# Complex-gated linear recurrence followed by grouped top-6 mixture of experts

A Trainium2 kernel in Tile, and a series of changes to it. Each change is traced through the code, then its result is given.

For each of the 4 batches the kernel normalizes the tokens, computes gates with TensorE, runs a chunked complex recurrence and adds the result to the input. `route` picks 6 of 32 experts for each token, and GpSimd scatters every token's row into the DRAM table `xg` at 6 places, with the row held in a `row` tile of the two-slot pool `rowp`. `tables` turns the expert counts into 128-row tiles; `pairs` reads two of them at a time, applies the expert weights held in `w_all` and scatters the results into the DRAM table `zz`, whose rows are then summed into the output. Scatters are exempt from automatic dependencies on one another because their rows are distinct, and hand-written `SYNC_DEP` edges make the readers of `xg` and `zz` wait for them. `in_order` links each engine's instructions with `NoSync` edges into the order that `ORDERS` lists.

## The inputs

The reference program's inputs, by name, type and shape:

~~~text
L0_attn_x: float32 [4, 512, 256]
L0_attn_W_in: float32 [256, 256]
L0_attn_b_in: float32 [256]
L0_attn_W_gx: float32 [8, 32, 16]
L0_attn_b_gx: float32 [8, 16]
L0_attn_W_ga: float32 [8, 32, 16]
L0_attn_b_ga: float32 [8, 16]
L0_attn_a_real: float32 [128]
L0_attn_a_imag: float32 [128]
L0_attn_W_out: float32 [256, 256]
L0_attn_b_out: float32 [256]
L0_ffn_gate_w: float32 [32, 256]
L0_ffn_w11: float32 [32, 128, 256]
L0_ffn_w33: float32 [32, 128, 256]
L0_ffn_w22: float32 [32, 256, 128]
L0_ffn_sw1: float32 [256, 256]
L0_ffn_sw2: float32 [256, 256]
L0_ffn_sw3: float32 [256, 256]
~~~

## The kernel

This version passes the check below. Parts that the changes do not touch are left out, as marked.

~~~python
import math
from contextlib import ExitStack
import concourse.bass as bass
import concourse.tile as tile
from concourse import mybir
from concourse.masks import make_identity
from concourse._compat import with_exitstack
F32 = mybir.dt.float32
I32 = mybir.dt.int32
AF = mybir.ActivationFunctionType
ALU = mybir.AluOpType
AX = mybir.AxisListType
ET = mybir.EngineType
PSUM = bass.MemoryType.PSUM
DRAM = bass.MemoryType.DRAM
SYNC_DEP = mybir.DependencyInfo(mybir.DependencyClass.Sync, mybir.DependencyReason.DATA)
P = 128
B, T, D = 4, 512, 256
KC = D // P
E, INTER = 32, 128
NSH = 2
G, TOPK_G, TOPK = 8, 4, 6
EPG = E // G
ROUTE_SCALE = 2.5
NT = T // P
EC = 4
CH = 32
NCH = T // CH
LN_EPS = 1e-5
TWO_PI = 2.0 * math.pi
GUESS = -553813026.0
ROOT_K, ROOT_B, ROOT_C, ROOT_A = 0.6123724357, 1.6064746802, 2.0412414523, 1.875
MAGIC = 1.5 * 2.0**23
C_BIN, C_BGX, C_BGA, C_AR, C_AI, C_BOUT, NVEC = 0, 2, 3, 4, 5, 6, 8
BPG = 4
NG = B // BPG
CAP = BPG * T
ROWS = E * CAP
NTILE = (TOPK * CAP - E) // P + E
NTILE += NTILE % 2
USUAL = 112
W_COL, D_COL, ROW = D, D + E, D + 2 * E
EARLY = 32
assert EARLY <= (TOPK * ((B - 1) * T - P) - E * (P - 1) + P - 1) // P
SOON = 16
assert SOON <= (TOPK * (B - 2) * T - E * (P - 1) + P - 1) // P
FAR = 1048576.0
NR = 8
AHEAD = 4
ORDERS = {
# ... lines 51 to 122 left out
def kernel_body(ctx, tc, x, w_in, w_gx, w_ga, vecs, w_out, gate, w11, w33, w22, sw1, sw3, sw2, out):
    nc = tc.nc
    V, A, PE, GP, SP = nc.vector, nc.scalar, nc.tensor, nc.gpsimd, nc.sync
    marks = []
    def work(name):
        marks.append((len(nc.cur_bb.bb.instructions), name))
    const = ctx.enter_context(tc.tile_pool(name="const", bufs=1))
    wts = ctx.enter_context(tc.tile_pool(name="wts", bufs=1))
    rowp = ctx.enter_context(tc.tile_pool(name="rowp", bufs=2))
    dram = ctx.enter_context(tc.tile_pool(name="dram", bufs=1, space=DRAM))
    tmp = ctx.enter_context(tc.tile_pool(name="tmp", bufs=1))
    small = ctx.enter_context(tc.tile_pool(name="small", bufs=1))
    ps_a = ctx.enter_context(tc.tile_pool(name="ps_a", bufs=2, space=PSUM))
    ps_x = ctx.enter_context(tc.tile_pool(name="ps_x", bufs=2, space=PSUM))
    ps_s = ctx.enter_context(tc.tile_pool(name="ps_s", bufs=2, space=PSUM))
    ps_m = ctx.enter_context(tc.tile_pool(name="ps_m", bufs=1, space=PSUM))
    ps_y = ctx.enter_context(tc.tile_pool(name="ps_y", bufs=1, space=PSUM))
    work("c")
    def load_x(b):
        work(f"i{b}")
        t = tmp.tile([P, KC, T], F32, tag="x", name=f"x_{b}", bufs=2)
        for i in range(2 if b == 0 else 1):
            cut = slice(i * T // 2, (i + 1) * T // 2) if b == 0 else slice(0, T)
            SP.dma_start(out=t[:, :, cut], in_=x[:, b, :, cut])
        work("c")
        return t
    xs = {0: load_x(0)}
    vec = const.tile([P, NVEC], F32, name="vec")
    SP.dma_start(out=vec, in_=vecs)
    win_sb = const.tile([P, KC, D], F32, name="win_sb")
# ... lines 153 to 156 left out
    for name, w in (("wgx_sb", w_gx), ("wga_sb", w_ga)):
        t = const.tile([P, KC, hpk * hj], F32, name=name)
        GP.memset(t, 0.0)
        wv = w.rearrange("(k h) i j -> h i k j", k=KC)
        for h in range(hpk):
            (A if name == "wga_sb" else SP).dma_start(out=t[h * hi : (h + 1) * hi, :, h * hj : (h + 1) * hj], in_=wv[h])
        gws.append(t)
    wgx_sb, wga_sb = gws
    xs[1] = load_x(1)
    wout_sb = const.tile([P, KC, D], F32, name="wout_sb")
    SP.dma_start(out=wout_sb, in_=w_out.rearrange("(k p) m -> p k m", p=P))
    gate_sb = const.tile([P, KC, E], F32, name="gate_sb")
    SP.dma_start(out=gate_sb, in_=gate)
    s1 = wts.tile([P, NSH, KC, INTER], F32, name="s1")
    s3 = wts.tile([P, NSH, KC, INTER], F32, name="s3")
    s2 = wts.tile([P, NSH, D], F32, name="s2")
    for t, s in ((s1, sw1), (s3, sw3), (s2, sw2)):
        SP.dma_start(out=t, in_=s)
    ident = const.tile([P, P], F32, name="ident")
    make_identity(nc, ident)
    ones = const.tile([P, P], F32, name="ones")
    V.memset(ones, 1.0)
    def column(name, value):
        t = const.tile([P, 1], F32, name=name)
        V.memset(t, value)
        return t
    magic, halfpi, one = column("magic", MAGIC), column("halfpi", math.pi / 2), column("one", 1.0)
    keep = const.tile([P, T], F32, name="keep")
    V.memset(keep, 1.0)
    V.memset(keep.rearrange("p (c s) -> p c s", s=CH)[:, :, 0:1], 0.0)
    carry = const.tile([P, B, NCH + 1], F32, name="carry")
    V.memset(carry, 0.0)
    before = const.tile([P, P], F32, name="before")
    GP.affine_select(out=before, in_=ones, pattern=[[1, P]], compare_op=ALU.is_gt, fill=0.0, base=0, channel_multiplier=-1)
    part = const.tile([P, 1], F32, name="part")
    GP.iota(part, pattern=[[0, 1]], base=0, channel_multiplier=1, allow_small_or_imprecise_dtypes=True)
    enums = const.tile([P, B * E], F32, name="enums")
    GP.iota(enums, pattern=[[1, B * E]], base=0, channel_multiplier=0, allow_small_or_imprecise_dtypes=True)
    enum = enums[:, :E]
    modulo = const.tile([P, B, E], F32, name="modulo")
    GP.iota(modulo, pattern=[[0, B], [1, E]], base=0, channel_multiplier=0, allow_small_or_imprecise_dtypes=True)
    left = const.tile([1, NT, E], F32, name="left")
    GP.iota(left, pattern=[[0, NT], [CAP, E]], base=-ROWS, channel_multiplier=0, allow_small_or_imprecise_dtypes=True)
    grp = const.tile([P, NT, G + 8 - TOPK_G], F32, name="grp")
    V.memset(grp, -1.0)
    cand = const.tile([P, NT, E + 8 - TOPK], F32, name="cand")
    V.memset(cand, -100.0)
    xg = dram.tile([ROWS, ROW], F32, name="xg")
    zz = dram.tile([CAP, TOPK, D], F32, name="zz")
    zx = dram.tile([2, B * T, D], F32, name="zx")
    blank = rowp.tile([P, NT, ROW], F32, tag="row", name="blank")[:, 0]
    V.memset(blank, 0.0)
    V.memset(blank[:, D_COL:], FAR)
    work("w")
    fill = SP.dma_start(out=xg.rearrange("(e c) d -> c e d", c=CAP)[:P], in_=blank.unsqueeze(1).to_broadcast([P, E, ROW]))
    puts = []
    sums = []
    def unordered(inst, earlier, key):
        if earlier:
            tc.declare_no_dep(inst.ins, group=key, reason="rows are distinct")
        tc.add_to_no_dep_group(key, inst.ins)
        earlier.append(inst)
    def after(inst, others):
        for o in others:
            tc.add_manual_dep(inst.ins, o.ins.name, SYNC_DEP, reason="rows of a table")
    w_all = wts.tile([P, E * (2 * INTER * KC + D)], F32, name="w_all")
    w13 = w_all[:, : E * KC * 2 * INTER].rearrange("p (w e f) -> p w e f", e=E, w=2)
    w2 = w_all[:, E * KC * 2 * INTER :].rearrange("p (e d) -> p e d", e=E)
    for c in range(E // EC):
# ... lines 226 to 234 left out
    def room(tag, b, name, *n):
        if b % 2 or (tag, b) == ("xn2", B - 1):
            return tmp.tile([P, *n, T], F32, tag=tag, name=f"{name}_{b}")
        return second[tag].rearrange("p (n t) -> p n t", t=T) if n else second[tag]
    work("cc")
    aim = const.tile([P, 1], F32, name="aim")
    V.tensor_scalar(aim, vec[:, C_AI : C_AI + 1], 1.0 / TWO_PI, None, ALU.mult)
    ar = vec[:, C_AR : C_AR + 1]
    sp_u = const.tile([P, 1], F32, name="sp_u")
    V.scalar_tensor_tensor(sp_u, ar, -1.0, ar, ALU.mult, ALU.max)
    A.activation(sp_u, sp_u, AF.Exp, scale=-1.0)
    sp_s = const.tile([P, 1], F32, name="sp_s")
    V.tensor_scalar(sp_s, sp_u, 2.0, None, ALU.add)
    V.reciprocal(sp_s, sp_s)
    V.tensor_mul(sp_s, sp_s, sp_u)
    sp_q = const.tile([P, 1], F32, name="sp_q")
    V.tensor_mul(sp_q, sp_s, sp_s)
    sp_p = const.tile([P, 1], F32, name="sp_p")
# ... lines 253 to 256 left out
    sp_m = const.tile([P, 1], F32, name="sp_m")
    V.tensor_scalar(sp_m, ar, 0.0, None, ALU.max)
    V.scalar_tensor_tensor(sp_m, sp_p, 2.0, sp_m, ALU.mult, ALU.add)
    hlog = const.tile([P, 1], F32, name="hlog")
    V.tensor_scalar(hlog, sp_m, -4.0, None, ALU.mult)
    glog = const.tile([P, 1], F32, name="glog")
    V.tensor_scalar(glog, sp_m, -8.0, None, ALU.mult)
    work("c")
    tokens = const.tile([P, B, NT], F32, name="tokens")
    GP.iota(tokens, pattern=[[TOPK * T, B], [TOPK * (P - 1), NT]], base=-1, channel_multiplier=TOPK,
            allow_small_or_imprecise_dtypes=True)
    ORDER = mybir.DependencyInfo(mybir.DependencyClass.NoSync, mybir.DependencyReason.SCHED_ONLY)
    def inverse_root(dst, v, b, which):
        var = small.tile([P, v.shape[1]], F32, tag=f"var{which}", name=f"var{which}_{b}")
        t = small.tile([P, v.shape[1]], F32, tag=f"nt{which}", name=f"nt{which}_{b}")
        V.tensor_scalar(var, v, LN_EPS, ROOT_K, ALU.add, ALU.mult)
        bits = dst.bitcast(I32)
        V.tensor_scalar(bits, var.bitcast(I32), 1, None, ALU.logical_shift_right)
        V.tensor_scalar(bits, bits, -1.0, GUESS, ALU.mult, ALU.add)
        V.tensor_mul(t, dst, dst)
# ... lines 277 to 282 left out
    def means(src, mv, b, which):
        st = small.tile([P, NT, 6], F32, tag=f"st{which}", name=f"st{which}_{b}")
        for j in range(NT):
            V.bn_stats(st[:, j], src[j])
            V.bn_aggr(mv[:, j], st[:, j])
    def scales(mv, b, which):
        n = mv.shape[1]
        rstd = small.tile([P, n], F32, tag=f"rstd{which}", name=f"rstd{which}_{b}")
        off = small.tile([P, n], F32, tag=f"off{which}", name=f"off{which}_{b}")
        inverse_root(rstd, mv[:, :, 1], b, which)
        V.scalar_tensor_tensor(off, mv[:, :, 0], -1.0, rstd, ALU.mult, ALU.mult)
        return rstd, off
    def normalize(dst, src, rstd, off, j0=0):
        for j in range(NT):
            A.activation(dst[j], src[j], AF.Identity, scale=rstd[:, j0 + j : j0 + j + 1], bias=off[:, j0 + j : j0 + j + 1])
    def to_features(dst, src, b, which):
        for k in range(KC):
            pool, tag = (ps_a, "a") if which == 1 else ((ps_y, "y"), (ps_m, "m"))[k] if b < B - 1 else (ps_x, "x1")
            pt = pool.tile([P, T], F32, tag=tag, name=f"pt{which}_{b}_{k}")
            for j in range(NT):
                PE.transpose(pt[:, j * P : (j + 1) * P], src[j][:, k * P : (k + 1) * P], ident)
            A.copy(dst[:, k], pt)
    def tokens_of(b, mv):
# ... lines 306 to 308 left out
        for q in range(NT // 2):
            pt = (ps_s if b == 1 else ps_a).tile([P, 2, D], F32, tag="gu" if b == 1 else "a", name=f"px_{b}_{q}")
            for i in range(2):
                j = 2 * q + i
                for k in range(KC):
                    PE.transpose(pt[:, i, k * P : (k + 1) * P], xb[:, k, j * P : (j + 1) * P], ident)
                src.append(pt[:, i])
        means(src, mv, b, 1)
        return src
    def biased(b):
        work(f"b{b}")
        for k in range(KC):
            A.activation(xs[b][:, k], xs[b][:, k], AF.Identity, bias=vec[:, C_BOUT + k : C_BOUT + k + 1])
    def gates(b, src, rstd, off, j0):
        work(f"g{b}")
        xnt = tmp.tile([P, NT, D], F32, tag="xnt", name=f"xnt_{b}")
        normalize([xnt[:, j] for j in range(NT)], src, rstd, off, j0)
        xn = tmp.tile([P, KC, T], F32, tag="xn", name=f"xn_{b}")
        to_features(xn, [xnt[:, j] for j in range(NT)], b, 1)
        xh = tmp.tile([P, KC, T], F32, tag="xh", name=f"xh_{b}", bufs=2)
        gx = tmp.tile([P, T], F32, tag="gx", name=f"gx_{b}", bufs=2)
        ga = tmp.tile([P, T], F32, tag="ga", name=f"ga_{b}", bufs=2)
        def inner():
            for m in range(KC):
                ph = ps_a.tile([P, T], F32, tag="a", name=f"ph_{b}_{m}")
                for k in range(KC):
                    PE.matmul(ph, win_sb[:, k, m * P : (m + 1) * P], xn[:, k], start=(k == 0), stop=(k == KC - 1))
                A.activation(xh[:, m], ph, AF.Identity, bias=vec[:, C_BIN + m : C_BIN + m + 1])
        if b:
            inner()
        for i, (g, w, col) in enumerate(((ga, wga_sb, C_BGA), (gx, wgx_sb, C_BGX))):
            pg = ps_a.tile([P, T], F32, tag="a", name=f"pg_{b}_{col}")
            half = w.shape[2]
            for k in range(KC):
                if b:
                    PE.matmul(pg[k * half : (k + 1) * half], w[:, k], xh[:, k], start=True, stop=True)
                else:
                    PE.matmul(pg, wg[:, i, k], xn[:, k], start=(k == 0), stop=(k == KC - 1))
# ... lines 347 to 354 left out
    def gate_weights():
        work("c")
        wt = tmp.tile([P, KC, D], F32, tag="v", name="w_in_t")
        pt = ps_m.tile([P, KC, D], F32, tag="m", name="pw")
# ... lines 359 to 362 left out
        pw = ps_y.tile([P, 2, KC, P], F32, tag="y", name="pwg")
        pb = ps_x.tile([P, 2], F32, tag="x1", name="pbg")
        half = hpk * hj
        for i, w in enumerate((wga_sb, wgx_sb)):
            for m in range(KC):
                for k in range(KC):
                    PE.matmul(pw[:, i, k, m * half : (m + 1) * half], wt[:, m, k * P : (k + 1) * P], w[:, m], start=True, stop=True)
                PE.matmul(pb[m * half : (m + 1) * half, i : i + 1], w[:, m], vec[:, C_BIN + m : C_BIN + m + 1], start=True, stop=True)
        wg = tmp.tile([P, 2, KC, P], F32, tag="w", name="w_gates")
        bg = const.tile([P, 2], F32, name="b_gates")
# ... lines 373 to 376 left out
    def two(v):
        return v.unsqueeze(1).to_broadcast([P, 2, T])
    def angles(b, ga, u, p):
        work(f"a{b}")
        def t512(tag):
            return room(tag, b, tag)
        def sincos(s, c, turns, sign):
            A.activation(c, turns, AF.Abs)
            A.activation(c, c, AF.Sin, scale=-TWO_PI, bias=halfpi)
            A.activation(s, turns, AF.Sin, scale=sign * TWO_PI)
# ... lines 387 to 393 left out
        ck = small.tile([P, NCH], F32, tag="ck", name=f"ck_{b}")
        cs = small.tile([P, NCH], F32, tag="cs", name=f"cs_{b}")
# ... lines 396 to 403 left out
        sphi = tmp.tile([P, T], F32, tag="sphi", name=f"sphi_{b}", bufs=2)
        cphi = tmp.tile([P, T], F32, tag="cphi", name=f"cphi_{b}", bufs=2)
        sincos(sphi, cphi, ph, 1.0)
        V.scalar_tensor_tensor(u, p, 1.0, u, ALU.add, ALU.mult)
        mag = ga
        A.activation(mag, u, AF.Identity, bias=one)
        n = p
        V.scalar_tensor_tensor(n, u, 2.0, u, ALU.add, ALU.mult)
# ... lines 412 to 428 left out
    def turned(b, xh, gx, sphi, cphi):
        work(f"f{b}")
        V.tensor_mul(xh, xh, two(gx))
        v = room("v", b, "v", 2)
        y = room("y", b, "y", 2)
        V.tensor_mul(v, xh, two(cphi))
        V.tensor_mul(y[:, 0], xh[:, 1], sphi)
        V.scalar_tensor_tensor(y[:, 1], xh[:, 0], -1.0, sphi, ALU.mult, ALU.mult)
        V.tensor_add(y, y, v)
        return y, v
    def scans(b, y, v, w, mag, sphi, cphi):
# ... lines 440 to 449 left out
        V.tensor_mul(hc, g, two(cphi))
        last = b == B - 1
        V.tensor_mul(hs[:, 1 if last else 0], g[:, 0], sphi)
        V.scalar_tensor_tensor(hs[:, 0 if last else 1], g[:, 1], -1.0, sphi, ALU.mult, ALU.mult)
        if last:
            V.tensor_add(hc, hc, hs)
        return hc, hs
    counts = [const.tile([P, E], F32, name=f"count_{b}") for b in range(B + 1)]
    V.memset(counts[0], 0.0)
    sure = const.tile([P, E], F32, name="sure")
    def scores(b, xn2):
        pl = (ps_m if b < B - 1 else ps_x).tile([P, NT, E], F32, tag="m" if b < B - 1 else "x1", name=f"pl_{b}")
        for t in range(NT):
            for k in range(KC):
                PE.matmul(pl[:, t], xn2[:, k, t * P : (t + 1) * P], gate_sb[:, k], start=(k == 0), stop=(k == KC - 1))
        sc = small.tile([P, NT, E], F32, tag="sc", name=f"sc_{b}")
        A.activation(sc, pl, AF.Sigmoid)
        return sc
    def route(b, sc, row):
        work(f"r{b}")
        def sm(tag, *shape, dt=F32):
            return small.tile([P, *shape], dt, tag=tag, name=f"{tag}_{b}")
# ... lines 472 to 492 left out
        sel = sm("sel", NT, E)
        V.tensor_scalar(sel, crep[:, :, :E], -2.0, None, ALU.is_equal)
        pr = (ps_m if b < B - 1 else ps_x).tile([P, NT, E], F32, tag="m" if b < B - 1 else "x1", name=f"pr_{b}")
        PE.matmul(pr, ones[:1], left, start=True, stop=False)
        PE.matmul(pr, ones, counts[b].unsqueeze(1).to_broadcast([P, NT, E]), start=False, stop=False)
        for t in range(NT - 1):
            PE.matmul(pr[:, t + 1 :], ones, sel[:, t : t + 1].to_broadcast([P, NT - 1 - t, E]), start=False, stop=False)
        PE.matmul(pr, before, sel, start=False, stop=True)
        w = sc
        V.reciprocal(den, den)
# ... lines 503 to 512 left out
        pos = rowp.tile([P, NT, 8], I32, tag="pos", name=f"pos_{b}")
        V.tensor_scalar(pos, tv, -1.0, float(ROWS), ALU.mult, ALU.add)
        for t in range(NT):
            for k in range(TOPK):
                i = GP.indirect_dma_start(
                    out=xg[:, :], out_offset=bass.IndirectOffsetOnAxis(ap=pos[:, t, k : k + 1], axis=0),
                    in_=row[:, t], in_offset=None, bounds_check=ROWS - 1, oob_is_err=False)
                unordered(i, puts, "puts")
                if b == B - 1 or (b, t) == (B - 2, NT - 1):
                    tc.add_to_no_dep_group("last", i.ins)
                if b >= B - 2:
                    tc.add_to_no_dep_group("two", i.ins)
                after(i, [fill])
        more = sm("more", E)
        if b == B - 2:
            V.tensor_reduce(more, sel[:, : NT - 1].rearrange("p t e -> p e t"), AX.X, ALU.add)
            V.tensor_tensor(sure, counts[b], more, ALU.add)
        V.tensor_reduce(more, sel.rearrange("p t e -> p e t"), AX.X, ALU.add)
        V.tensor_tensor(counts[b + 1], counts[b], more, ALU.add)
    def attend(b, hc, hs, mv):
        work(f"t{b}")
        xb = xs.pop(b)
        x1 = [ps_x.tile([P, 2, D], F32, tag="x1", name=f"x1_{b}_{q}") for q in range(NT // 2)]
# ... lines 536 to 540 left out
        for j in range(NT):
            cut = slice(j * P, (j + 1) * P)
            PE.matmul(outs[j], hc[:, 0, cut], wout_sb[:, 0], start=False, stop=False)
            last = b == B - 1
            PE.matmul(outs[j], hc[:, 1, cut], wout_sb[:, 1], start=False, stop=last and j % 2 == 1)
            if not last:
                PE.matmul(outs[j], hs[:, 0, cut], wout_sb[:, 1], start=False, stop=False)
                PE.matmul(outs[j], hs[:, 1, cut], wout_sb[:, 0], start=False, stop=(j % 2 == 1))
        means(outs, mv, b, 2)
        return x1, outs
    def scored(b, x1, outs, rstd, off):
        work(f"t{b}")
        row = rowp.tile([P, NT, ROW], F32, tag="row", name=f"row_{b}")
# ... lines 554 to 558 left out
        o = tmp.tile([P, NT, D], F32, tag="xnt", name=f"xs_{b}")
# ... lines 560 to 563 left out
    def shared(b, xn2):
        work(f"h{b}")
        a = tmp.tile([P, NSH, T], F32, tag="xn" if b < B - 1 else "y", name=f"sa_{b}")
        for i in range(NSH):
            pool, tag = (ps_s, "gu") if b < B - 1 else (ps_a, "a")
            pg = pool.tile([P, T], F32, tag=tag, name=f"sg_{b}_{i}")
            pu = pool.tile([P, T], F32, tag=tag, name=f"su_{b}_{i}")
# ... lines 571 to 575 left out
        o = tmp.tile([P, NT, D], F32, tag="xnt" if b < B - 1 else "v", name=f"so_{b}")
        for q in range(NT // 2):
            py = (ps_s if b < B - 1 else ps_x).tile([P, 2, D], F32, tag="gu" if b < B - 1 else "x1", name=f"sy_{b}_{q}")
# ... lines 579 to 585 left out
    def total(b, c, up):
        pc = ps_a.tile([P, E], F32, tag="a", name=f"pc_{b}")
        PE.matmul(pc, ones, c, start=True, stop=True)
        n = None
        if b == B:
            n = const.tile([P, E], F32, name="tn")
            V.tensor_copy(n, pc)
        nt = const.tile([P, E], F32, name=f"tiles_{b}")
        V.tensor_scalar(nt, pc, 1.0 / P, half if up else -half, ALU.mult, ALU.add)
        V.tensor_scalar(nt, nt, MAGIC, MAGIC, ALU.add, ALU.subtract)
        return nt, n
    def tables(early, done, ends, n):
        name = "e" if early else "l"
        S = len(ends)
        L = S * E
        def sm(tag, *shape, dt=F32):
            return const.tile([P, *shape], dt, name=tag + name)
        def st(tag):
            return small.tile([P, B, E], F32, tag=tag, name=tag + name)[:, :S]
        def flat(t):
            return t.rearrange("p s e -> p (s e)")
        prev, nt, cum, base = st("tprev"), st("tnt"), st("tcum"), st("tbase")
        at = done
        for i, m in enumerate(ends):
            if at is None:
                V.memset(prev[:, i], 0.0)
                V.tensor_copy(nt[:, i], m)
            else:
                V.tensor_copy(prev[:, i], at)
                V.tensor_tensor(nt[:, i], m, at, ALU.subtract)
            at = m
        V.tensor_tensor_scan(flat(cum), ones[:, :L], flat(nt), 0.0, ALU.mult, ALU.add)
        V.tensor_sub(base, cum, nt)
        if early:
            room_ = st("ttake")
            V.tensor_scalar(room_, base, -1.0, float(EARLY), ALU.mult, ALU.add)
            V.scalar_tensor_tensor(room_, room_, 0.0, nt, ALU.max, ALU.min)
            done = sm("taken", E)
            V.tensor_reduce(done, room_.rearrange("p s e -> p e s"), AX.X, ALU.add)
        V.tensor_sub(base, base, prev)
        le, ec, ex = st("ttake"), sm("tec", 1), sm("tex", 1)
        V.tensor_scalar(flat(le), flat(cum), part, 0.0, ALU.is_le, ALU.add, accum_out=ec)
        V.tensor_scalar(ec, ec, float(L - 1), None, ALU.min)
        jk, bt, off, col = st("ttake"), sm("tbt", 1), sm("toff", 1), sm("tcol", 3)
        V.scalar_tensor_tensor(flat(jk), enums[:, :L], ec, flat(base), ALU.is_equal, ALU.mult, accum_out=bt)
        V.scalar_tensor_tensor(flat(jk), enums[:, :L], ec, flat(modulo[:, :S]), ALU.is_equal, ALU.mult, accum_out=ex)
        V.tensor_sub(off, part, bt)
        V.tensor_copy(col[:, 0:1], ex)
# ... lines 634 to 636 left out
        else:
            V.tensor_scalar(off, off, float(P), None, ALU.mult)
            nn, lim = sm("tnn", 1), sm("tlim", 1)
            V.scalar_tensor_tensor(jk[:, 0], enum, ex, n, ALU.is_equal, ALU.mult, accum_out=nn)
# ... lines 641 to 645 left out
        pt = ps_a.tile([P, P], F32, tag="a", name="ptt" + name)
        PE.transpose(pt[:nc_], col[:, :nc_], ident)
        W = EARLY if early else P
        reg = const.tile([2, W], I32, name="treg" + name)
        V.tensor_copy(reg, pt[:2, :W])
        dg = tmp.tile([P, 2, P], F32, tag="th" if early else "w", name="tdg" + name)
        for i in range(nc_ - 1):
            V.tensor_scalar(dg[:, i], ident, col[:, 2 * i : 2 * i + 1], None, ALU.mult)
        pb = ps_a.tile([P, 2, P], F32, tag="a", name="pb" + name)
        PE.matmul(pb[:, : nc_ - 1], ones, dg[:, : nc_ - 1], start=True, stop=True)
        et, had = sm("tet", W), sm("thad", W)
        V.tensor_copy(et, pb[:, 0, :W])
# ... lines 658 to 666 left out
    def moments(which, b, n):
        return small.tile([P, n, 2], F32, tag=f"mv{which}", name=f"mv{which}_{b}")
    def first_half(b):
        if b not in xs:
            xs[b] = load_x(b)
        mv = moments(1, b, NT)
        src = tokens_of(b, mv)
        made = gates(b, src, *scales(mv, b, 1), 0)
        biased(b)
        return made
# ... lines 677 to 702 left out
    for b in range(1, B):
        work(f"n{b}")
        ends.append(total(b, counts[b], True)[0])
        if b == 2:
            two_rows = total("f", counts[b], False)[0]
# ... lines 708 to 710 left out
    upto = const.tile([P, E], F32, name="upto")
    V.tensor_tensor(upto, ends[0], two_rows, ALU.min)
    early, taken = tables(True, None, [upto, two_rows, full], None)
    mv = moments(2, B - 1, NT)
    x1, outs = attend(B - 1, *h, mv)
# ... lines 716 to 722 left out
    work("nl")
    last, n = total(B, counts[B], True)
    for m in ends[:2]:
        V.tensor_tensor(m, m, taken, ALU.max)
    late, _ = tables(False, taken, ends + [last], n)
    def again(tag, bufs, name, *shape):
        t = tmp.tile([P, *shape], F32, tag=tag, name=name, bufs=bufs)
        return t if len(shape) == 1 else t.rearrange("p a b -> p (a b)")
    def part_of(t, i, *shape):
        n = math.prod(shape)
        names = "abc"[: len(shape)]
        return t[:, i * n : (i + 1) * n].rearrange(f"p ({' '.join(names)}) -> p {' '.join(names)}", **dict(zip(names, shape)))
# ... lines 735 to 738 left out
    b_w = [again(tag, bufs, "b_w" + tag, T) for tag, bufs in (("ph", 1), ("gx", 2), ("ga", 2), ("sphi", 2), ("cphi", 2))]
    b_w.append(again("x", 2, "b_wx", KC, T)[:, :T])
    b_xt = [part_of(b_sphi, 0, 2, KC, P), part_of(b_cphi, 0, 2, KC, P)]
    b_silu = [part_of(b_gx, i, 2, P) for i in range(2)]
# ... lines 743 to 746 left out
    def of(t):
        return (early, t) if t < EARLY else (late, t - EARLY)
    def number(t, which, engine, most):
        c, i = divmod(t, NR)
        if (c, which) not in regs:
            (reg, _, _, _), t0 = of(c * NR)
            loads, regs[c, which] = nc.values_load_multi_w_load_instructions(
                reg[which % 2 : which % 2 + 1, t0 : t0 + NR], engines=[engine], min_val=0, max_val=most,
                skip_runtime_bounds_check_because="both are clamped where they are computed")
            for i0 in loads if used[which] else ():
                tc.add_manual_dep(i0.ins, used[which][max(0, len(used[which]) - 3)], ORDER, reason="few registers")
        return regs[c, which][i]
    st = {}
    def read(p):
        work(f"l{p}")
        st[p] = [b_rows[p % AHEAD]]
        for i in range(2):
            d = SP.dma_start(out=st[p][0][:, i], in_=xg[bass.ds(number(2 * p + i, 1, ET.SP, ROWS - P), P), :])
            if 2 * p + i < EARLY:
                tc.declare_no_dep(d.ins, group="two" if 2 * p + i < SOON else "last", reason="the rows of these tiles were written before")
                after(d, puts[: second_last if 2 * p + i < SOON else first])
            else:
                after(d, puts)
            used[1].append(d.ins.name)
    def spread(p):
        work(f"x{p}")
        rows = st[p][0]
        (_, et, had, _), t0 = of(2 * p)
        more = p > 5 and p % 2
        pt = (ps_a if more else ps_m).tile([P, 2, KC, P], F32, tag="a" if more else "m", name=f"pxt_{p}")
        for i in range(2):
# ... lines 778 to 781 left out
        oh = small.tile([P, 2, E], F32, tag="oh", name=f"oh_{p}", bufs=2)
        ee = et[:, t0 : t0 + 2].unsqueeze(2).to_broadcast([P, 2, E])
        V.tensor_tensor(oh, enum.unsqueeze(1).to_broadcast([P, 2, E]), ee, ALU.is_equal)
        pick = small.tile([P, 2, 2, E], F32, tag="pick", name=f"pick_{p}", bufs=2)
        V.tensor_tensor(pick, rows[:, :, D:].rearrange("p i (w e) -> p i w e", e=E),
                        oh.unsqueeze(2).to_broadcast([P, 2, 2, E]), ALU.mult)
        cd = small.tile([P, 2, 2], F32, tag="cd", name=f"cd_{p}", bufs=4)
        V.tensor_reduce(cd, pick, AX.X, ALU.add)
        place = small.tile([P, 2], I32, tag="place", name=f"place_{p}", bufs=12)
        V.tensor_tensor(place, cd[:, :, 1], had[:, t0 : t0 + 2], ALU.add)
        st[p] = [xt, cd, place]
    def weights(p):
        work(f"k{p}")
        for i in range(2):
            e = number(2 * p + i, 2, ET.DVE, E - 1)
            c = V.tensor_copy(b_w[(2 * p + i) % len(b_w)].rearrange("p w k i -> p w (k i)"),
                              w13[:, :, bass.ds(e, 1)].rearrange("p w o f -> p w (o f)"))
            used[2].append(c.ins.name)
    def up(p):
        work(f"u{p}")
        xt, cd, place = st[p]
        gu = ps_s.tile([P, 2, 2, P], F32, tag="gu", name=f"gu_{p}")
# ... lines 804 to 813 left out
    def down(p):
        work(f"d{p}")
        a, cd, place = st.pop(p)
        more = p % 2
        py = (ps_x if more else ps_y).tile([P, 2, D], F32, tag="x1" if more else "y", name=f"y_{p}")
        for i in range(2):
            e = number(2 * p + i, 0, ET.PE, E - 1)
            m = PE.matmul(py[:, i], a[:, i], w2[:, bass.ds(e, 1)].rearrange("p o d -> p (o d)"), start=True, stop=True)
            used[0].append(m.ins.name)
        y = part_of(b_y[p % len(b_y)], 0, 2, D)
        for i in range(2):
            A.activation(y[:, i], py[:, i], AF.Copy, scale=cd[:, i, 0:1])
        for i in range(2):
            s = GP.indirect_dma_start(
                out=zz.rearrange("t k d -> (t k) d"), out_offset=bass.IndirectOffsetOnAxis(ap=place[:, i : i + 1], axis=0),
                in_=y[:, i], in_offset=None, bounds_check=TOPK * CAP - 1, oob_is_err=False)
            unordered(s, sums, "sums")
            tc.declare_no_dep(s.ins, group="parts", reason="the rows of these tokens were written before")
    z_a, z_b = ([again(tag, 1, "z_" + tag, 4 * D) for tag in tags] for tags in (("v", "w"), ("y", "xn2")))
    o_t = again("xh", 2, "o_t", KC, T).rearrange("p (k t) -> p k t", k=KC)
    def pairs(p0, p1, beside={}):
        for p in range(p0, min(p0 + AHEAD, p1)):
            read(p)
        for p in range(p0, p1 + 2):
            if p < p1:
                weights(p)
                spread(p)
            if p + AHEAD < p1:
                read(p + AHEAD)
            if p0 <= p - 1 < p1:
                up(p - 1)
            if p0 <= p - 2 < p1:
                down(p - 2)
            for act, n in beside.get(p, ()):
                act(n)
    DONE = [(TOPK * (b + 1) * T + E * (P - 1)) // P for b in range(B - 1)]
    DONE = [max(n + n % 2, 2 * E) for n in DONE]
    def halves(n):
        return [part_of(t[n % 2], 0, 4, D) for t in (z_a, z_b)]
    def part_read(n, name=None):
        work(name or f"m{n}")
        za, zb = halves(n)
        key = f"after{n}"
        for i in sums[DONE[n // NT] :]:
            tc.add_to_no_dep_group(key, i.ins)
        at = slice(n * P, (n + 1) * P)
        for d in (SP.dma_start(out=za, in_=zz[at, :4]), SP.dma_start(out=zb[:, :2], in_=zz[at, 4:])):
            if len(sums) > DONE[n // NT]:
                tc.declare_no_dep(d.ins, group=key, reason="the rows of these tokens were written before")
            after(d, sums[: DONE[n // NT]])
            tc.add_to_no_dep_group("parts", d.ins)
        SP.dma_start(out=zb[:, 2:], in_=zx[:, at].rearrange("i p d -> p i d"))
    def part_sum(n, name=None):
        work(name or f"e{n}")
# ... lines 868 to 872 left out
        pt = ps_a.tile([P, KC, P], F32, tag="a", name=f"pz_{n}")
# ... lines 874 to 876 left out
        if j == NT - 1:
            SP.dma_start(out=out[:, b], in_=o_t)
    base = (B - 1) * T
    rest = []
    def rest_read(_):
        work("y0")
        for i in range(2):
            t = rowp.tile([P, NT, ROW], F32, tag="row", name=f"rest_{i}")[:, :, :D]
            SP.dma_start(out=t, in_=zx[i, base:].rearrange("(j p) d -> p j d", p=P))
            rest.append(t)
        V.tensor_add(rest[0], rest[0], rest[1])
    LAG, beside = 9, {}
    early_parts = 2 * NT
    for n in range(early_parts):
        b, j = divmod(n, NT)
        at = DONE[b] // 2 + LAG + 2 * j
        beside.setdefault(at, []).append((part_read, n))
        beside.setdefault(min(at + 3, USUAL // 2 + 1), []).append((part_sum, n))
    for n in range(early_parts, early_parts + NT, 2):
        beside[USUAL // 2 + 1] += [(part_read, n), (part_read, n + 1), (part_sum, n), (part_sum, n + 1)]
    beside[USUAL // 2 - LAG].append((rest_read, 0))
    pairs(0, USUAL // 2, beside)
    def in_order():
        program = nc.cur_bb.bb.instructions
        queue = {}
        for (k, name), (end, _) in zip(marks, marks[1:] + [(len(program), "")]):
            for i in program[k:end]:
                queue.setdefault((i.engine, name), []).append(i)
        for engine, order in ORDERS.items():
            last = None
            for item in order.split():
                name, _, n = item.partition(":")
                for i in [queue[engine, name].pop(0) for _ in range(int(n or 1))]:
                    if last is not None:
                        tc.add_manual_dep(i, last.name, ORDER, reason="the engine's order")
                    last = i
    in_order()
    more = nc.values_load(late[3], min_val=0, max_val=NTILE - EARLY, skip_runtime_bounds_check_because="so many are left")
    used = {0: [], 1: [], 2: []}
    with tc.If(more > USUAL - EARLY):
        pairs(USUAL // 2, NTILE // 2)
    work("z")
    half = TOPK // 2
    zs = part_of(w_all, 0, NT, TOPK, D)
    behind = {}
    def queued(engine, inst):
        if engine in behind:
            tc.add_manual_dep(inst.ins, behind[engine].ins.name, ORDER, reason="the queue's order")
        behind[engine] = inst
    for j, h in ((0, None), (1, None), (2, None), (3, 0), (3, 1)):
        engine = (SP, A)[j % 2 if h is None else h]
        cut = slice(0, TOPK) if h is None else slice(h * half, (h + 1) * half)
        d = engine.dma_start(out=zs[:, j, cut], in_=zz[base + j * P : base + (j + 1) * P, cut])
        after(d, sums)
        queued(engine, d)
    o = again("xn", 1, "o_last", KC, T).rearrange("p (k t) -> p k t", k=KC)
    for j in range(NT):
        z = zs[:, j]
        pt = ps_a.tile([P, KC, P], F32, tag="a", name=f"pl_{j}")
        if j < NT - 1:
            V.tensor_tensor(z[:, :half], z[:, :half], z[:, half:], ALU.add)
            V.tensor_tensor(z[:, 0], z[:, 0], z[:, 1], ALU.add)
            V.tensor_tensor(z[:, 0], z[:, 0], z[:, 2], ALU.add)
            parts = [rest[0][:, j], z[:, 0]]
        else:
            V.tensor_tensor(z[:, 0], z[:, 0], z[:, 1], ALU.add)
            V.tensor_tensor(z[:, 0], z[:, 0], z[:, 2], ALU.add)
            V.tensor_tensor(z[:, 3], z[:, 3], z[:, 4], ALU.add)
            parts = [rest[0][:, j], z[:, 0], z[:, 5], z[:, 3]]
        for i, t in enumerate(parts):
            for k in range(KC):
# ... lines 948 to 952 left out
def kernel(**inputs):
    import numpy as np
    import concourse.bacc as bacc
    from concourse.bass_utils import run_bass_kernel_spmd
    def get(name):
        return np.asarray(inputs[name])
    def attn(name):
        return get("L0_attn_" + name)
    def up(w):
        return w.reshape(-1, INTER, KC, P).transpose(3, 0, 2, 1)
    cols = [attn("b_in").reshape(2, P), attn("b_gx").reshape(1, P), attn("b_ga").reshape(1, P),
            attn("a_real").reshape(1, P), attn("a_imag").reshape(1, P), attn("b_out").reshape(2, P)]
    args = {
# ... lines 966 to 970 left out
        "w_out": attn("W_out"),
        "gate": get("L0_ffn_gate_w").reshape(E, KC, P).transpose(2, 1, 0),
        "w11": up(get("L0_ffn_w11")),
        "w33": up(get("L0_ffn_w33")),
        "w22": get("L0_ffn_w22").transpose(2, 0, 1),
        "sw1": up(get("L0_ffn_sw1")),
        "sw3": up(get("L0_ffn_sw3")),
        "sw2": get("L0_ffn_sw2").reshape(D, NSH, INTER).transpose(2, 1, 0),
    }
    nc = bacc.Bacc("TRN2", target_bir_lowering=False, num_devices=1)
    arrays, aps = {}, []
    for name, a in args.items():
        a = np.ascontiguousarray(a)
        arrays[f"in_{name}_dram"] = a
        aps.append(nc.dram_tensor(f"in_{name}_dram", a.shape, mybir.dt.from_np(a.dtype), kind="ExternalInput").ap())
    aps.append(nc.dram_tensor("out_dram", (P, B, KC, T), F32, kind="ExternalOutput").ap())
# ... lines 987 to 992 left out
~~~

## The check

Each version is built for the chip and then run in the instruction-level simulator with its race detector on. The run must end, and the outputs must be finite and agree with the reference within bounds. A version can fail by a data race (a PSUM bank conflict among them), a semaphore race, a deadlock, NaN or inf, wrong values, a read of memory that it has not written, or a refusal by the build. The simulator fills memory that was never written with NaN and refuses most reads of bytes that still belong to an earlier tile. Tile gives a tile its slot at its first write; tiles of one tag take their slots in the order in which the code first writes them, while other ready work may be reordered; a deadlock over slots is found when the kernel is built.

## Change 1, to the kernel above

~~~diff
--- before.py
+++ after.py
@@ -216,6 +216,8 @@
             tc.declare_no_dep(inst.ins, group=key, reason="rows are distinct")
         tc.add_to_no_dep_group(key, inst.ins)
         earlier.append(inst)
+    still = const.tile([1, 256], mybir.dt.bfloat16, name="still")
+    scatters = set()
     def after(inst, others):
         for o in others:
             tc.add_manual_dep(inst.ins, o.ins.name, SYNC_DEP, reason="rows of a table")
@@ -454,6 +456,7 @@
         if last:
             V.tensor_add(hc, hc, hs)
         return hc, hs
+    idle = const.tile([1, 256], mybir.dt.bfloat16, name="idle")
     counts = [const.tile([P, E], F32, name=f"count_{b}") for b in range(B + 1)]
     V.memset(counts[0], 0.0)
     sure = const.tile([P, E], F32, name="sure")
@@ -523,6 +526,7 @@
                 if b >= B - 2:
                     tc.add_to_no_dep_group("two", i.ins)
                 after(i, [fill])
+                scatters.add(i.ins.name)
         more = sm("more", E)
         if b == B - 2:
             V.tensor_reduce(more, sel[:, : NT - 1].rearrange("p t e -> p e t"), AX.X, ALU.add)
@@ -828,6 +832,7 @@
                 out=zz.rearrange("t k d -> (t k) d"), out_offset=bass.IndirectOffsetOnAxis(ap=place[:, i : i + 1], axis=0),
                 in_=y[:, i], in_offset=None, bounds_check=TOPK * CAP - 1, oob_is_err=False)
             unordered(s, sums, "sums")
+            scatters.add(s.ins.name)
             tc.declare_no_dep(s.ins, group="parts", reason="the rows of these tokens were written before")
     z_a, z_b = ([again(tag, 1, "z_" + tag, 4 * D) for tag in tags] for tags in (("v", "w"), ("y", "xn2")))
     o_t = again("xh", 2, "o_t", KC, T).rearrange("p (k t) -> p k t", k=KC)
@@ -910,6 +915,9 @@
                     if last is not None:
                         tc.add_manual_dep(i, last.name, ORDER, reason="the engine's order")
                     last = i
+                    if i.name in scatters:
+                        last = GP.memset(still, 0.0).ins
+                        tc.add_manual_dep(last, i.name, ORDER, reason="scatters at a distance")
     in_order()
     more = nc.values_load(late[3], min_val=0, max_val=NTILE - EARLY, skip_runtime_bounds_check_because="so many are left")
     used = {0: [], 1: [], 2: []}
~~~

The change records scatter names in `scatters`, lets `in_order` issue a GpSimd memset of `still` behind each recorded scatter in the chain, and allocates an unused tile `idle`. Two things are to be checked: whether instructions traced earlier can be scheduled behind memsets traced inside `in_order`, and whether the dependencies among the writes of `still` agree with that chain.

The loop that fills `queue` ends before the first `GP.memset(still, 0.0)`, and its last slice stops at a `len(program)` taken earlier, so no memset enters `queue` and `pop(0)` takes what it took without them. A memset has two predecessors: its scatter, through `tc.add_manual_dep(last, i.name, ORDER, ...)`, and the previous memset. The next chained instruction then hangs on `last`, the memset. An edge from a scatter to its successor has become two edges through a node that nothing outside the chain feeds. No circle arises, and the memset needs no slot but that of `still`, so it is ready once its scatter is placed, although it is traced late.

The writes of `still` carry no `declare_no_dep`, so each depends automatically on the one before and gets a wait. The race detector needs that wait: the Trainium skill's GPSIMD page says that a Pool instruction's completion does not hold back the next one. The memsets are traced while the chain is walked, so both orders agree. `idle` is never written and takes no slot.

Verdict: it passes the check.

Result: the version passed the check.

## Change 2, to the kernel above

~~~diff
--- before.py
+++ after.py
@@ -216,6 +216,15 @@
             tc.declare_no_dep(inst.ins, group=key, reason="rows are distinct")
         tc.add_to_no_dep_group(key, inst.ins)
         earlier.append(inst)
+    pauses = {}
+    breaks = []
+    def pause(inst):
+        m = GP.memset(idle, 0.0)
+        if breaks:
+            tc.declare_no_dep(m.ins, group="breaks", reason="one engine writes it, nobody reads it")
+        tc.add_to_no_dep_group("breaks", m.ins)
+        breaks.append(m)
+        pauses[inst.ins.name] = m.ins
     def after(inst, others):
         for o in others:
             tc.add_manual_dep(inst.ins, o.ins.name, SYNC_DEP, reason="rows of a table")
@@ -454,6 +463,7 @@
         if last:
             V.tensor_add(hc, hc, hs)
         return hc, hs
+    idle = const.tile([1, 256], mybir.dt.bfloat16, name="idle")
     counts = [const.tile([P, E], F32, name=f"count_{b}") for b in range(B + 1)]
     V.memset(counts[0], 0.0)
     sure = const.tile([P, E], F32, name="sure")
@@ -523,6 +533,7 @@
                 if b >= B - 2:
                     tc.add_to_no_dep_group("two", i.ins)
                 after(i, [fill])
+                pause(i)
         more = sm("more", E)
         if b == B - 2:
             V.tensor_reduce(more, sel[:, : NT - 1].rearrange("p t e -> p e t"), AX.X, ALU.add)
@@ -829,6 +840,7 @@
                 in_=y[:, i], in_offset=None, bounds_check=TOPK * CAP - 1, oob_is_err=False)
             unordered(s, sums, "sums")
             tc.declare_no_dep(s.ins, group="parts", reason="the rows of these tokens were written before")
+            pause(s)
     z_a, z_b = ([again(tag, 1, "z_" + tag, 4 * D) for tag in tags] for tags in (("v", "w"), ("y", "xn2")))
     o_t = again("xh", 2, "o_t", KC, T).rearrange("p (k t) -> p k t", k=KC)
     def pairs(p0, p1, beside={}):
@@ -899,17 +911,21 @@
     def in_order():
         program = nc.cur_bb.bb.instructions
         queue = {}
+        breaks = {b.name for b in pauses.values()}
         for (k, name), (end, _) in zip(marks, marks[1:] + [(len(program), "")]):
             for i in program[k:end]:
-                queue.setdefault((i.engine, name), []).append(i)
+                if i.name not in breaks:
+                    queue.setdefault((i.engine, name), []).append(i)
         for engine, order in ORDERS.items():
             last = None
             for item in order.split():
                 name, _, n = item.partition(":")
                 for i in [queue[engine, name].pop(0) for _ in range(int(n or 1))]:
-                    if last is not None:
-                        tc.add_manual_dep(i, last.name, ORDER, reason="the engine's order")
-                    last = i
+                    for i in (i, pauses.get(i.name)):
+                        if i is not None:
+                            if last is not None:
+                                tc.add_manual_dep(i, last.name, ORDER, reason="the engine's order")
+                            last = i
     in_order()
     more = nc.values_load(late[3], min_val=0, max_val=NTILE - EARLY, skip_runtime_bounds_check_because="so many are left")
     used = {0: [], 1: [], 2: []}
~~~

The change issues a GpSimd memset of `idle` after every scatter, exempts these memsets from automatic dependencies on one another, and has `in_order` chain each one traced before it runs behind its scatter. Two things are to be checked: whether successive writes of `idle` are ordered as the race detector requires, and whether the memsets that `pause` issues inside `tc.If`, after `in_order` has run, are validly ordered.

`pause` puts every memset into the group `"breaks"` and, from the second on, calls `tc.declare_no_dep(m.ins, group="breaks", ...)`, which removes the automatic dependency on the earlier writes. `in_order` links them with `ORDER`, whose class is `NoSync`: it fixes the place in the queue and creates no wait. In `route(0)` the memsets behind two successive scatters both write all 256 elements of `idle`. The scatter between them reads `row` and `pos` and never touches `idle`, so it brings no wait on the first memset. By the Trainium skill's GPSIMD page, completion gates only what waits on the instruction's semaphore. The second write of `idle` is unsynchronized with the first, which is a data race.

Inside `tc.If`, `pairs(USUAL // 2, NTILE // 2)` issues 16 more memsets without even an `ORDER` edge. They lack the same wait but stand behind `route`, so the race is met there.

A chip would not be harmed: `idle` lies in one partition, served by one core, every write is zero and nobody reads it. Only the simulator's rule is broken.

Verdict: it fails with a data race.

Result: the version failed with a data race.

~~~text
RaceCondition: Single-core race (core 0)
WRITE(idle_205) without proper synchronization with prior op WRITE(idle_205) which is Pool instruction #17, but this WRITE is only synchronized with Pool instructions through #15.
Prior Instruction I-692 :  PL Memset out=[dt.bfloat16@idle_205_set:[[256, 1], [1, 256]]] mode=Const constant=0 
Current Instruction I-696 :  PL Memset out=[dt.bfloat16@idle_205_set:[[256, 1], [1, 256]]] mode=Const constant=0 
~~~

## Change 3, on top of change 1

~~~diff
--- before.py
+++ after.py
@@ -456,7 +456,6 @@
         if last:
             V.tensor_add(hc, hc, hs)
         return hc, hs
-    idle = const.tile([1, 256], mybir.dt.bfloat16, name="idle")
     counts = [const.tile([P, E], F32, name=f"count_{b}") for b in range(B + 1)]
     V.memset(counts[0], 0.0)
     sure = const.tile([P, E], F32, name="sure")
@@ -832,7 +831,6 @@
                 out=zz.rearrange("t k d -> (t k) d"), out_offset=bass.IndirectOffsetOnAxis(ap=place[:, i : i + 1], axis=0),
                 in_=y[:, i], in_offset=None, bounds_check=TOPK * CAP - 1, oob_is_err=False)
             unordered(s, sums, "sums")
-            scatters.add(s.ins.name)
             tc.declare_no_dep(s.ins, group="parts", reason="the rows of these tokens were written before")
     z_a, z_b = ([again(tag, 1, "z_" + tag, 4 * D) for tag in tags] for tags in (("v", "w"), ("y", "xn2")))
     o_t = again("xh", 2, "o_t", KC, T).rearrange("p (k t) -> p k t", k=KC)
~~~

The change removes the tile `idle` and stops recording the scatters into `zz`, so that `in_order` issues a memset of `still` only behind the scatters into `xg`. Two things are to be checked: whether the memsets traced inside `in_order` can be scheduled before the instructions chained behind them, and whether the scatters into `zz` remain correctly ordered without memsets between them.

`scatters` now receives names only in `route`, 4 × 6 = 24 per batch. For each, `in_order` traces `GP.memset(still, 0.0)` after `queue` is complete, ties it to its scatter and hands it to the next chained instruction as `last`. Its only other predecessor is the previous memset, which stands earlier in the same chain. It needs nothing that the instruction behind it produces, so it is ready once its scatter is placed. The successive writes of `still` keep their automatic write-after-write dependency, because no `declare_no_dep` names them, and so each waits for the one before.

A scatter into `zz` now leaves `last = i`, so its successor hangs on the scatter itself. `unordered(s, sums, "sums")` states that the rows are distinct, so two of these scatters need no wait between them. The readers bring their own: `part_read` calls `after(d, sums[: DONE[n // NT]])`, with 64, 80 and 104 scatters, and the last loads call `after(d, sums)`, all through `SYNC_DEP`. The memsets wrote only `still`, so nothing of `zz` rested on them. `idle` was never accessed.

Verdict: it passes the check.

Result: the version passed the check.

## Change 4, to the kernel above

~~~diff
--- before.py
+++ after.py
@@ -216,6 +216,15 @@
             tc.declare_no_dep(inst.ins, group=key, reason="rows are distinct")
         tc.add_to_no_dep_group(key, inst.ins)
         earlier.append(inst)
+    pauses = {}
+    breaks = []
+    def pause(inst):
+        m = GP.memset(idle, 0.0)
+        if breaks:
+            tc.declare_no_dep(m.ins, group="breaks", reason="one engine writes it, nobody reads it")
+        tc.add_to_no_dep_group("breaks", m.ins)
+        breaks.append(m)
+        pauses[inst.ins.name] = m.ins
     def after(inst, others):
         for o in others:
             tc.add_manual_dep(inst.ins, o.ins.name, SYNC_DEP, reason="rows of a table")
@@ -454,6 +463,7 @@
         if last:
             V.tensor_add(hc, hc, hs)
         return hc, hs
+    idle = const.tile([1, 256], mybir.dt.bfloat16, name="idle")
     counts = [const.tile([P, E], F32, name=f"count_{b}") for b in range(B + 1)]
     V.memset(counts[0], 0.0)
     sure = const.tile([P, E], F32, name="sure")
@@ -523,6 +533,7 @@
                 if b >= B - 2:
                     tc.add_to_no_dep_group("two", i.ins)
                 after(i, [fill])
+                pause(i)
         more = sm("more", E)
         if b == B - 2:
             V.tensor_reduce(more, sel[:, : NT - 1].rearrange("p t e -> p e t"), AX.X, ALU.add)
@@ -829,6 +840,7 @@
                 in_=y[:, i], in_offset=None, bounds_check=TOPK * CAP - 1, oob_is_err=False)
             unordered(s, sums, "sums")
             tc.declare_no_dep(s.ins, group="parts", reason="the rows of these tokens were written before")
+            pause(s)
     z_a, z_b = ([again(tag, 1, "z_" + tag, 4 * D) for tag in tags] for tags in (("v", "w"), ("y", "xn2")))
     o_t = again("xh", 2, "o_t", KC, T).rearrange("p (k t) -> p k t", k=KC)
     def pairs(p0, p1, beside={}):
@@ -907,9 +919,11 @@
             for item in order.split():
                 name, _, n = item.partition(":")
                 for i in [queue[engine, name].pop(0) for _ in range(int(n or 1))]:
-                    if last is not None:
-                        tc.add_manual_dep(i, last.name, ORDER, reason="the engine's order")
-                    last = i
+                    for i in (i, pauses.get(i.name)):
+                        if i is not None:
+                            if last is not None:
+                                tc.add_manual_dep(i, last.name, ORDER, reason="the engine's order")
+                            last = i
     in_order()
     more = nc.values_load(late[3], min_val=0, max_val=NTILE - EARLY, skip_runtime_bounds_check_because="so many are left")
     used = {0: [], 1: [], 2: []}
~~~

The change issues a GpSimd memset of `idle` after every scatter, exempts these memsets from automatic dependencies on one another, and has `in_order` chain the memset found in `pauses` behind its scatter. Two things are to be checked: whether `queue` holds for each name the instructions that `ORDERS` counts, each chained once, and whether successive writes of `idle` are ordered as the race detector requires.

In `route`, `pause(i)` traces a memset right behind each scatter, on the same engine and under the same mark. The loop that fills `queue` keeps both, so in the GpSimd list of `r0` m0 stands right behind s0, m1 right behind s1 and so on. Taking s0 chains s0, then `pauses.get(i.name)`, which is m0, and sets `last` to m0. The next entry of that list is m0 again, and `tc.add_manual_dep(i, last.name, ORDER, ...)` makes it wait for itself. m0 can never be placed, nor can s1, which hangs on it. The list of `r1` closes on itself the same way.

`rowp` has two slots for tag `row`. Once `blank` is released, the rows of batches 0 and 1 hold both, and each is freed only after its 24 scatters, which read `in_=row[:, t]`. Those never finish, so the row of batch 2 gets no slot: the build deadlocks.

The writes of `idle` are a second fault: `"breaks"` removes their dependencies and `ORDER` is `NoSync`, so no wait separates them. That race needs a run, and the build stops first.

Verdict: it deadlocks.

Result: the version deadlocked.

~~~text
DeadlockException: Deadlock detected!
Tile row_2_1311 (needed by I-1312, InstActivation from kernel.py::306) is waiting for a slot of tag 'row' of pool 'rowp' (bufs=2); all of that tag's slots are held by row_0_564, row_1_944.
If the tiles on a line above must be live at the same time, raise bufs= for their tag or give some of them another tag.
  line 1001, in kernel: with tile.TileContext(nc) as tc:
~~~
